# A change to a kernel

A Trainium2 kernel in raw Bass. Each change is traced through the code before it is run; then its result is given, and at the end why.

## The inputs

From the reference program:

~~~python
kernel_name = 'mk_adaln_d2_jaxref_r8_ca90e5'
~~~

The reference program's inputs, by name, type and shape:

~~~text
L0_attn_hidden_states: float32 [8, 256, 128]
L0_attn_Wq: float32 [128, 128]
L0_attn_bq: float32 [128]
L0_attn_Wv: float32 [128, 128]
L0_attn_bv: float32 [128]
L0_attn_anomaly_matrix: float32 [128, 128]
L0_ffn_router_w: float32 [128, 8]
L0_ffn_router_b: float32 [8]
L0_ffn_sw1: float32 [128, 256]
L0_ffn_sb1: float32 [256]
L0_ffn_sw2: float32 [256, 128]
L0_ffn_sb2: float32 [128]
L0_ffn_rw1: float32 [8, 128, 256]
L0_ffn_rb1: float32 [8, 256]
L0_ffn_rw2: float32 [8, 256, 128]
L0_ffn_rb2: float32 [8, 128]
L0_c: float32 [8, 128]
L0_wmod: float32 [128, 768]
L1_attn_Wq: float32 [128, 128]
L1_attn_bq: float32 [128]
L1_attn_Wk: float32 [128, 128]
L1_attn_bk: float32 [128]
L1_attn_Wv: float32 [128, 128]
L1_attn_bv: float32 [128]
L1_attn_temperature: float32 [16, 1, 1]
L1_ffn_gate_w: float32 [8, 128]
L1_ffn_w_gate: float32 [8, 128, 176]
L1_ffn_w_up: float32 [8, 128, 176]
L1_ffn_w_down: float32 [8, 176, 128]
L1_ffn_sw_gate: float32 [128, 176]
L1_ffn_sw_up: float32 [128, 176]
L1_ffn_sw_down: float32 [176, 128]
L1_ffn_shared_gate_w: float32 [1, 128]
L1_c: float32 [8, 128]
L1_wmod: float32 [128, 768]
~~~

## The kernel

This version passes the check below. Parts that the changes do not touch are left out, as marked.

~~~python
from contextlib import ExitStack
import concourse.bass as bass
from concourse import mybir
D = 128
B, S = 8, 256
TOK = B * S
NT = TOK // D
TPB = S // D
NP = B // 2
TPP = NT // NP
PT = TOK // NP
E = 8
H0 = 256
C0 = H0 // D
# ... lines 15 to 29 left out
def two_block_adaln(nc, a, out, scratch):
    fp32, fp32r = mybir.dt.float32, mybir.dt.float32r
    bf16, u32 = mybir.dt.bfloat16, mybir.dt.uint32
    ACT, ALU, AX = mybir.ActivationFunctionType, mybir.AluOpType, mybir.AxisListType
    with ExitStack() as ctx:
        def sb(name, shape, dt=fp32):
            return ctx.enter_context(nc.sbuf_tensor(name, shape, dt))
        def sem(name):
            return ctx.enter_context(nc.semaphore(name))
        X = sb("X", [128, NT, D])
# ... lines 40 to 45 left out
        with ExitStack() as early:
# ... lines 47 to 49 left out
            PRT = sb_early("PRT", [128, B, TPB, S])
            tqT = sb_early("tqT", [128, TOK])
            V = sb_early("V", [128, NT, D])
            w0q = sb_early("w0q", [128, D]); w0v = sb_early("w0v", [128, D]); w0a = sb_early("w0a", [128, D])
            b0v = sb_early("b0v", [128, D])
            mrow0 = sb_early("mrow0", [128, B, D])
# ... lines 56 to 59 left out
        ident = sb("ident", [128, 128])
        ones = sb("ones", [128, 128])
        iota = sb("iota", [128, E])
# ... lines 63 to 70 left out
        hidh = sb("hidh", [128, 3, PT], fp32r)
        hidl = sb("hidl", [128, 3, PT], fp32r)
        O = sb("O", [128, 2, GPB, S])
        def ex1(g, j):
            return EX[:, g % 4, j, :] if g % 4 < 3 else EX3[:, j, :]
        stage1 = tmp[:, :, :].rearrange("p r n -> p (r n)")[:, 0:FP]
# ... lines 77 to 83 stand in the diff
        rw1 = sb("rw1", [128, E + 1])
        WH = sb("WH", [128, 3 * FP], fp32r)
        WL = sb("WL", [128, 3 * FP], fp32r)
        wmod = sb("wmod", [128, 2, 6 * D])
        act_out = wmod[:, :, :].rearrange("p l n -> p (l n)").rearrange("p (r n) -> p r n", r=3)
        cT = sb("cT", [128, 2, B]); scT = sb("scT", [128, 2, B])
        G = sb("G", [128, GR, PT])
        mrow1 = sb("mrow1", [128, B, D])
        mcol = sb("mcol", [128, 2, 6, B])
        gtmc = sb("gtmc", [128, 2, B])
        st = sb("st", [128, NT, 6]); mv = sb("mv", [128, 4, NT, 2])
        ve = sb("ve", [128, 4, NT]); rstd = sb("rstd", [128, 4, NT])
# ... lines 96 to 102 stand in the diff
        lg = sb("lg", [128, RP, E + 1]); ld = sb("ld", [128, RP, E + 1]); ex = sb("ex", [128, RP, E + 1])
        nmr = sb("nmr", [128, RP]); top = sb("top", [128, RP, 8]); tix = sb("tix", [128, RP, 8], u32)
# ... lines 105 to 111 stand in the diff
        nm1 = sb("nm1", [128, 4, HPG, 2]); Z1 = sb("Z1", [128, 4, HPG, 2])
# ... lines 113 to 120 stand in the diff
                 "s0_ps", "nm0_ready", "p0_ready", "pt_ps", "pt_sb", "c0_ps", "c0_read", "x0_ready",
                 "w0_high", "w0_low", "zeroed", "stage_loaded", "w1_high", "w1_low",
# ... lines 123 to 127 left out
                 "o1_ready", "gated", "x1_ready", "v_step", "pool_const"]
        for k in range(4):
            names += [f"ve_ready{k}", f"rstd_ready{k}", f"xn_ready{k}", f"xt_ps{k}", f"xt_sb{k}"]
        s = {n: sem(n) for n in names}
        ld_x = [sem(f"ld_x{p}") for p in range(NP)]
        kv_out = [sem(f"kv_out{r}") for r in range(KVR)]
        kv_in = [sem(f"kv_in{p}") for p in range(NP)]
        ao_out = [sem(f"ao_out{b}") for b in range(B)]
# ... lines 136 to 141 stand in the diff
            return v.rearrange("(p n) -> p n", n=n)
        def tiles(p):
# ... lines 144 to 148 left out
        def cols(p):
            return slice(PT * p, PT * p + PT)
        def block0(i):
            return (i + E * C0) % STEPS0
# ... lines 153 to 157 left out
            return 1 if q < NP * E else len(experts_of(q - NP * E))
        def gates_loaded(q):
# ... lines 160 to 199 stand in the diff
            load(b1q[:, :], per_partition(a["L1_attn_bq"], 1), "ld_w1")
            load(b1k, a["L1_attn_bk"].partition_broadcast(128), "ld_w1")
            load(temp[:, :], a["tempT"], "ld_w1")
            load(rw1[:, 0:E], a["gate_wT"], "ld_r1")
            load(rw1[:, E:E + 1], a["shared_gateT"], "ld_r1")
            def load_experts_1(w):
                sp.wait_ge(s["zeroed"], w + 1)
                if w < 2:
                    routed, shared = (("L1_ffn_w_gate", "L1_ffn_sw_gate"), ("L1_ffn_w_up", "L1_ffn_sw_up"))[w]
                    sp.dma_start(stage1[:, 0:E * H1].rearrange("p (e i) -> p e i", e=E),
                                 a[routed].rearrange("e d i -> d e i")).then_inc(s["stage_loaded"], 16)
                    sp.dma_start(stage1[:, E * H1:F1], a[shared]).then_inc(s["stage_loaded"], 16)
                else:
# ... lines 213 to 217 left out
                    sp.dma_start(down[:, n, :], a["L1_ffn_sw_down"][0:D, :]).then_inc(s["stage_loaded"], 16)
                    sp.dma_start(down[0:H1 - D, n + 1, :], a["L1_ffn_sw_down"][D:H1, :]
                                 ).then_inc(s["stage_loaded"], 16)
            def gates_store(n):
                sp.wait_ge(s["wt_sb"], n + 1)
                sp.dma_start(scratch["gw"][n, 0:E + n // NP, :], WT[0:E + n // NP, n % 2, :]).then_inc(gw_out, 16)
            def gate_load(q):
# ... lines 225 to 228 left out
                if first:
                    sp.wait_ge(gw_out, 16 * (n + 1))
                if q >= GR:
                    sp.wait_ge(s["bc_read"], gates_used(q - GR))
# ... lines 233 to 242 left out
            def kv_store(p, part=None):
                for t in tiles(p) if part is None else tiles(p)[2 * part:2 * part + 2]:
                    sp.wait_ge(s["kvs_ready"], t + 1)
                    sp.dma_start(scratch["kv"][:, t * D:(t + 1) * D, :].rearrange("o p c -> p o c"),
                                 kvs[:, t % KVR, :, :].bitcast(fp32)).then_inc(kv_out[t % KVR], 16)
            def kv_load(p, heads=range(HPG)):
                for r in range(KVR):
                    sp.wait_ge(kv_out[r], 16 * TPP * (p + 1) // KVR)
                if p >= 2:
                    sp.wait_ge(s["s1_ps"], HPG * GPP * (p - 1))
# ... lines 253 to 259 left out
            def attention_out(b):
                sp.wait_ge(s["o1_ready"], GPB * (b + 1))
                for j in range(HPG):
                    dst = scratch["ao"][b * S:(b + 1) * S, :].rearrange(
                        "(g j d h) c -> j d g (h c)", j=HPG, d=DH, h=2)[j]
                    sp.dma_start(dst, O[32 * j:32 * j + DH, b % 2, :, :]).then_inc(ao_out[b], 16)
                sp.wait_ge(ao_out[b], 16 * HPG)
# ... lines 267 to 269 left out
            def store_rows(p):
                sp.wait_ge(s["z_read"], NP + p + 1)
                sp.dma_start(out.rearrange("(t p) d -> p t d", p=128)[:, TPP * p:TPP * p + TPP, :],
                             X[:, TPP * p:TPP * p + TPP, :]).then_inc(stored, 16)
# ... lines 274 to 317 left out
            sp.wait_ge(stored, 16 * NP)
        @block.gpsimd
        def _(pool):
# ... lines 321 to 327 stand in the diff
                nc.gpsimd.tensor_tensor(rstd[:, k, ts], ve[:, k, ts], mhalf[:, 0:TPP], ALU.pow
                                        ).then_inc(s[f"rstd_ready{k}"], 1)
            def norm(p):
                pool.wait_ge(s["ss_ready"], p + 1)
                ts = slice(TPP * p, TPP * p + TPP)
                nc.gpsimd.tensor_tensor(nrm[:, ts], ss[:, ts], phalf[:, 0:TPP], ALU.pow
                                        ).then_inc(s["nrm_ready"], 1)
            def add_attention0(b):
                pool.wait_ge(s["c0_read"], b + 1)
                ts = slice(TPB * b, TPB * b + TPB)
                nc.gpsimd.tensor_tensor(X[:, ts, :], X[:, ts, :], ctmp[:, b % 2, :, :], ALU.add
                                        ).then_inc(s["x0_ready"], 1)
            def low_weights(n):
                pool.wait_ge(s["w0_high"], n + 1)
                c = slice(4 * D * n, 4 * D * n + 4 * D)
                nc.gpsimd.tensor_tensor(WL[:, c], stage0[:, c], WH[:, c].bitcast(fp32), ALU.subtract
                                        ).then_inc(s["w0_low"], 1)
            def low_input(l, p):
                n = NP * l + p
                pool.wait_ge(s["xh_ready"], n + 1)
# ... lines 348 to 371 stand in the diff
                    pool.wait_ge(s["down_done"], u - 2)
                nc.gpsimd.tensor_tensor(hidl[:, u % 3, :], source, hidh[:, u % 3, :].bitcast(fp32), ALU.subtract
                                        ).then_inc(s["low_ready"], 1)
            for u in range(NP * STEPS0):
                p, i = divmod(u, STEPS0)
                low_part(u, act_out[:, u % 3, :] if i < C0 else hidf0[:, u % 4, :])
# ... lines 378 to 413 left out
            def attention_residual(b):
# ... lines 415 to 420 left out
                nc.gpsimd.tensor_tensor(X[:, ts, :], X[:, ts, :], AO[:, ts, :], ALU.add).then_inc(s["x1_ready"], 1)
# ... lines 422 to 451 left out
        def _(dve):
            v = nc.vector
            step = [0]
            def link(ins):
                step[0] += 1
                ins.then_inc(s["v_step"], 1)
                dve.wait_ge(s["v_step"], step[0])
            def guard(dst, gate, tmp):
                v.tensor_scalar(tmp, gate, 0.0, 2.0, ALU.is_ge, ALU.mult)
                link(v.scalar_tensor_tensor(out=gate, in0=gate, scalar=-1.0, in1=gate, op0=ALU.mult, op1=ALU.max))
                link(v.tensor_scalar(gate, gate, 0.25, None, ALU.max))
                return v.scalar_tensor_tensor(out=dst, in0=tmp, scalar=-1.0, in1=gate,
                                              op0=ALU.add, op1=ALU.mult)
            def pair(p):
                return slice(TPP * p, TPP * p + TPP)
            def ln_stats(k, p, half=None):
# ... lines 468 to 482 left out
            def ln_apply(k, p, half=None):
                dve.wait_ge(s[f"rstd_ready{k}"], p + 1)
                if k >= 1:
                    dve.wait_ge(s[f"xt_ps{k - 1}"], p + 1)
                for t in {None: tiles(p), 0: tiles(p)[0:2], 1: tiles(p)[2:4]}[half]:
                    last = v.tensor_scalar(SC[:, t, :], X[:, t, :], mv[:, k, t, 0:1],
                                           rstd[:, k, t:t + 1], ALU.subtract, ALU.mult)
                if half != 0:
                    last.then_inc(s[f"xn_ready{k}"], 1)
            def router_logits(l, p):
# ... lines 493 to 505 left out
            def router_weights(l, p, part):
# ... lines 507 to 555 left out
            def kv(*ts):
                for t in ts:
# ... lines 558 to 562 left out
                    v.tensor_tensor(kvf[:, t % 2, 0, :], ps[:, 0:D], b1v[:, :], ALU.add)
                    link(v.scalar_tensor_tensor(out=kvf[:, t % 2, 1, :], in0=ps[:, D:2 * D],
                                                scalar=temp[:, t % 2:t % 2 + 1], in1=b1kt[:, t % 2, :],
                                                op0=ALU.mult, op1=ALU.add))
                    link(v.tensor_copy(kvs[:, t % KVR, 0:4:2, :], kvf[:, t % 2, :, :]))
# ... lines 568 to 583 stand in the diff
            def norms(p):
                dve.wait_ge(s["nrm_ready"], p + 1)
                link(v.tensor_scalar(rn[:, pair(p)], nrm[:, pair(p)], 1e-9, None, ALU.add))
                link(v.reciprocal(rn[:, pair(p)], rn[:, pair(p)]))
                if p >= 2:
                    dve.wait_ge(s["rn_ps"], p - 1)
                v.tensor_tensor(dg[:, p % 2, :, :], ident[:, :].unsqueeze(1).broadcast_to([128, TPP, D]),
                                rn[:, pair(p)].unsqueeze(2).broadcast_to([128, TPP, D]), ALU.mult
                                ).then_inc(s["dg_ready"], 1)
            def unit_input(p):
                dve.wait_ge(s["rn_ps"], p + 1)
                v.tensor_tensor(XT[:, cols(p)], XT[:, cols(p)], P[:, bank_rn[p], :], ALU.mult
                                ).then_inc(s["xt_sb0"], 1)
            def values(p):
                dve.wait_ge(s["v0_ps"], p + 1)
                v.tensor_tensor(V[:, pair(p), :],
                                P[:, bank_v0[p], :].rearrange("p (t d) -> p t d", d=D),
                                b0v[:, :].unsqueeze(1).broadcast_to([128, TPP, D]), ALU.add).then_inc(s["v0_sb"], 1)
# ... lines 602 to 615 stand in the diff
                    t = TPB * b + i
                    last = v.scalar_tensor_tensor(out=ctmp[:, b % 2, i, :], in0=P[:, bank_c0(b), i * D:(i + 1) * D],
                                                  scalar=nz[:, t:t + 1], in1=mrow0[:, b, :],
                                                  op0=ALU.mult, op1=ALU.mult)
                last.then_inc(s["c0_read"], 1)
            def statistics0(p):
# ... lines 622 to 674 stand in the diff
                p, i = divmod(u, STEPS0)
                if i >= C0:
                    q = p * E + i // C0 - 1
# ... lines 678 to 681 left out
                    v.tensor_tensor(hidf0[:, u % 4, :], P[:, bank_up(u), :], G[:, q % GR, :],
                                    ALU.mult).then_inc(s["bc_read"], 1)
# ... lines 684 to 693 left out
                if p >= 1:
# ... lines 695 to 702 left out
                    if i == 17 and p == 1:
                        dve.wait_ge(s["ld_w1"], 16 * N_LD["ld_w1"])
# ... lines 705 to 711 left out
            def maxima(g, h):
                bank = bank_s1(g, 2 * h)
                dve.wait_ge(s["s1_ps"], HPG * g + 2 * h + 2)
                v.tensor_reduce(nm1[:, g % 4, 2 * h:2 * h + 2, :],
                                P[:, bank:bank + 2, :].rearrange("p j (h s) -> p (j h) s", h=2),
                                AX.X, ALU.max, negate=True).then_inc(s["nm1_ready"], 1)
# ... lines 718 to 767 left out
            for n in range(NP * C1):
# ... lines 769 to 778 left out
                v.tensor_tensor(hidf[:, n % 2, :], P[:, bank_u(n), :], G[:, q % GR, :],
                                ALU.mult).then_inc(s["bc_read"], 1)
# ... lines 781 to 787 left out
                if p in (0, 1) and i in (5, 7):
                    ln_stats(3, p + 2, i // 2 - 2)
# ... lines 790 to 796 left out
        @block.scalar
# ... lines 798 to 806 stand in the diff
                for h in range(2):
                    b = 2 * p + h
                    last = sc.activation(XT[:, b * S:(b + 1) * S], P[:, bank_xt0[p], h * S:(h + 1) * S],
                                         ACT.Identity, bias=mcol[:, 0, 0, b:b + 1], scale=mcol[:, 0, 1, b:b + 1])
                last.then_inc(s["hh_ready"], 1)
                act.wait_ge(s["hh_ready"], 2 * p + 1)
                sc.activation(HH[:, cols(p)], XT[:, cols(p)], ACT.Square).then_inc(s["hh_ready"], 1)
            def high_weights(n):
                c = slice(4 * D * n, 4 * D * n + 4 * D)
                sc.activation(WH[:, c], stage0[:, c], ACT.Copy).then_inc(s["w0_high"], 1)
            def queries0(p):
                act.wait_ge(s["q0_ps"], p + 1)
# ... lines 819 to 830 stand in the diff
                for h in range(2):
                    b = 2 * p + h
                    last = sc.activation(XT[:, b * S:(b + 1) * S], P[:, MISC, h * S:(h + 1) * S], ACT.Identity,
                                         bias=mcol[:, l, m, b:b + 1], scale=mcol[:, l, m + 1, b:b + 1])
                last.then_inc(s[f"xt_sb{k}"], 1)
            def high_input(l, p):
# ... lines 837 to 839 left out
                sc.activation(XH[:, p % 2, :], XT[:, cols(p)], ACT.Copy).then_inc(s["xh_ready"], 1)
            def router_exp(l, p):
                act.wait_ge(s["rd_ready"], NP * l + p + 1)
# ... lines 843 to 889 stand in the diff
                sc.activation(qT[:, cols(p)], P[:, MISC, :], ACT.Identity, bias=b1q[:, :]).then_inc(s["q1_sb"], 1)
            def high_part(u, source):
                if u >= 3:
                    act.wait_ge(s["down_done"], u - 2)
                sc.activation(hidh[:, u % 3, :], source, ACT.Copy).then_inc(s["high_ready"], 1)
            act.wait_ge(s["ld_b"], 16 * N_LD["ld_b"])
            act.wait_ge(s["ld_w1"], 16 * N_LD["ld_w1"])
            def high0(u):
                p, i = divmod(u, STEPS0)
                if i >= C0:
                    act.wait_ge(s["bc_read"], p * E * C0 + i - C0 + 1)
# ... lines 901 to 904 left out
            for u in range(NP * STEPS0):
# ... lines 906 to 908 left out
                if i < C0 and p >= 1:
                    act.wait_ge(s["low_ready"], (p - 1) * STEPS0 + C0)
                sc.activation(act_out[:, u % 3, :] if i < C0 else P[:, bank_up(u), :], P[:, bank_up(u), :], ACT.Gelu,
                              bias=ub0[:, e, c:c + 1]).then_inc(s["act_ready"], 1)
# ... lines 913 to 956 left out
            def high1(n):
                act.wait_ge(s["bc_read"], NP * E * C0 + n + 1)
                high_part(base + n, hidf[:, n % 2, :])
            for n in range(NP * C1):
# ... lines 961 to 966 left out
                sc.activation(act_out[:, n % 3, :], P[:, bank_g(n), :], ACT.Silu).then_inc(s["gact_ready"], 1)
# ... lines 968 to 982 left out
        def _(pe):
            mm = nc.tensor.matmul
            reader = {}
            def claim(bank, who, value):
                if bank in reader:
                    pe.wait_ge(*reader[bank])
                reader[bank] = (s[who], value)
            def split_mm(bank, w, m, xh, xl, start, stop):
# ... lines 991 to 1001 stand in the diff
                pe.wait_ge(s[f"xn_ready{k}"], p + 1)
                claim(bank, f"xt_sb{k}", p + 1)
                for i, t in enumerate(tiles(p)):
                    last = nc.tensor.transpose(P[:, bank, i * D:(i + 1) * D], SC[:, t, :], ident[:, :])
                last.then_inc(s[f"xt_ps{k}"], 1)
# ... lines 1007 to 1019 stand in the diff
                pe.wait_ge(s["hh_ready"], 2 * p + 2)
                claim(bank_ss[p], "ss_ready", p + 1)
                for i, t in enumerate(tiles(p)):
                    last = mm(P[:, bank_ss[p], i:i + 1], HH[:, t * D:(t + 1) * D], ones[:, 0:1], start=True, stop=True)
                last.then_inc(s["ss_ps"], 1)
            def norms(p):
                pe.wait_ge(s["dg_ready"], p + 1)
                claim(bank_rn[p], "xt_sb0", p + 1)
                mm(P[:, bank_rn[p], :], ones[:, :], dg[:, p % 2, :, :].rearrange("p t d -> p (t d)"),
                   start=True, stop=True).then_inc(s["rn_ps"], 1)
            def project_q0(p):
                pe.wait_ge(s["xt_sb0"], p + 1)
                claim(bank_q0[p], "q0_sb", p + 1)
                mm(P[:, bank_q0[p], :], w0q[:, :], XT[:, cols(p)], start=True, stop=True).then_inc(s["q0_ps"], 1)
            def project_v0(p):
                claim(bank_v0[p], "v0_sb", p + 1)
                for i, t in enumerate(tiles(p)):
                    last = mm(P[:, bank_v0[p], i * D:(i + 1) * D], XT[:, t * D:(t + 1) * D], w0v[:, :],
                              start=True, stop=True)
                last.then_inc(s["v0_ps"], 1)
            def anomaly_queries(p):
                pe.wait_ge(s["q0_sb"], p + 1)
                claim(bank_tq[p], "tq_sb", p + 1)
                mm(P[:, bank_tq[p], :], w0a[:, :], qT[:, cols(p)], start=True, stop=True).then_inc(s["tq_ps"], 1)
            def scores0(b):
                pe.wait_ge(s["tq_sb"], b // 2 + 1)
# ... lines 1046 to 1051 left out
            def transpose_numerators(b):
                pe.wait_ge(s["p0_ready"], TPB * (b + 1))
                claim(bank_pt(b), "pt_sb", b + 1)
                for j in range(TPB):
                    for i in range(TPB):
                        last = nc.tensor.transpose(P[:, bank_pt(b), j * S + i * D:j * S + (i + 1) * D],
                                                   PR[:, TPB * b + i, j * D:(j + 1) * D], ident[:, :])
                last.then_inc(s["pt_ps"], 1)
            def context0(b):
                pe.wait_ge(s["pt_sb"], b + 1)
                pe.wait_ge(s["v0_sb"], b // 2 + 1)
                claim(bank_c0(b), "c0_read", b + 1)
                for i in range(TPB):
                    for j in range(TPB):
                        last = mm(P[:, bank_c0(b), i * D:(i + 1) * D], PRT[:, b, j, i * D:(i + 1) * D],
                                  V[:, TPB * b + j, :], start=(j == 0), stop=(j == TPB - 1))
                last.then_inc(s["c0_ps"], 1)
# ... lines 1069 to 1092 left out
            def project_q(p):
                pe.wait_ge(s["xt_sb2"], p + 1)
                claim(MISC, "q1_sb", p + 1)
                mm(P[:, MISC, :], w1q[:, :], XT[:, cols(p)], start=True, stop=True).then_inc(s["q1_ps"], 1)
            def project_kv(n):
                claim(bank_kv(n), "kvs_ready", 2 * n + 2)
                for i in range(2):
                    t = 2 * n + i
                    last = mm(P[:, bank_kv(n), i * 2 * D:(i + 1) * 2 * D], XT[:, t * D:(t + 1) * D],
# ... lines 1102 to 1153 stand in the diff
            pe.wait_ge(s["ld_w1"], 16 * N_LD["ld_w1"])
            def down0(u):
# ... lines 1156 to 1158 left out
                if i == 0:
                    claim(bank_y0[p], "y_sb", p + 1)
                pe.wait_ge(s["high_ready"], u + 1)
                pe.wait_ge(s["low_ready"], u + 1)
                last = split_mm(bank_y0[p], (STEPS0 + block0(i)) * D, D, hidh[:, u % 3, :], hidl[:, u % 3, :],
                                i == 0, i == STEPS0 - 1)
# ... lines 1165 to 1171 stand in the diff
                    pe.wait_ge(s["xl_ready"], p + 1)
                if i < C0:
                    claim(bank_up(u), "act_ready", u + 1)
                else:
                    claim(bank_up(u), "bc_read", p * E * C0 + i - C0 + 1)
# ... lines 1177 to 1229 left out
            for g in range(NG):
# ... lines 1231 to 1243 left out
                if g == 9:
                    pe.wait_ge(s["ld_r1"], 16 * N_LD["ld_r1"])
# ... lines 1246 to 1294 left out
                    tokens_back(1, p - 1)
# ... lines 1296 to 1309 stand in the diff
bank_y1 = [5, 4, 5, 4]
# ... lines 1311 to 1314 left out
def bank_s0(b):
    return b % 2
def bank_pt(b):
    return 2 + b % 2
# ... lines 1319 to 1331 left out
def kernel(**inputs):
# ... lines 1333 to 1344 left out
    put("ub0T", ub.reshape((E + 1) * C0, D).T)
# ... lines 1346 to 1348 left out
    put("ident", np.eye(128, dtype=np.float32))
    put("iota", np.arange(E, dtype=np.float32))
    nc = bacc.Bacc("TRN2", target_bir_lowering=False, num_devices=1, dynamic_dma_scratch_size=8192)
    aps = {n: nc.dram_tensor(f"in_{n}", v.shape, mybir.dt.float32, kind="ExternalInput").ap()
# ... lines 1353 to 1358 stand in the diff
    r = run(nc, [{f"in_{n}": v for n, v in arrays.items()}], core_ids=[0])
    return r.results[0]["out"].reshape(B, S, D)
~~~

## The check

Each version is built for the chip and then run in the instruction-level simulator with its race detector on. The run must end, and the outputs must be finite and agree with the reference within bounds. A version can fail by a data race, a semaphore race, a deadlock, NaN or inf, wrong values, a read of memory that it has not written, or a refusal by the build. The simulator fills memory that was never written with NaN and refuses most reads of bytes that still belong to an earlier tile.

## Change 1, to the kernel above

~~~diff
--- before.py
+++ after.py
@@ -77,7 +77,7 @@
         b0q = sb("b0q", [128, 1])
         rw0 = sb("rw0", [128, E]); rb0 = sb("rb0", [128, E])
         ub0 = sb("ub0", [128, E + 1, C0]); sb2 = sb("sb2", [128, 1])
-        db0 = sb("db0", [E, D])
+        db0 = sb("db0", [128, D])
         w1q = sb("w1q", [128, D]); w1vk = sb("w1vk", [128, 2 * D]); b1q = sb("b1q", [128, 1])
         b1v = sb("b1v", [128, D]); b1kt = sb("b1kt", [128, 2, D])
         temp = sb("temp", [128, 2])
@@ -96,7 +96,7 @@
         mhalf = sb("mhalf", [128, NT]); phalf = sb("phalf", [128, NT])
         dg = tmp[:, 0:4:3, :].rearrange("p r (t d) -> p r t d", d=D); ss = sb("ss", [128, NT]); nrm = sb("nrm", [128, NT])
         rn = sb("rn", [128, NT])
-        nm0 = sb("nm0", [128, NT]); nms0 = sb("nms0", [128, NT]); Z0 = sb("Z0", [128, NT])
+        nm0 = sb("nm0", [128, NT]); warm = sb("warm", [128, 1]); gr = sb("gr", [B, 2 * D]); grt = sb("grt", [B, 2 * D]); Z0 = sb("Z0", [128, NT])
         nz = sb("nz", [128, NT])
         ctmp = tmp[:, 1, :].rearrange("p (r t d) -> p r t d", r=2, d=D)
         RP = 2 * TPP
@@ -105,7 +105,7 @@
         tif = sb("tif", [128, RP, 2]); tden = sb("tden", [128, RP]); trc = sb("trc", [128, RP])
         tw = sb("tw", [128, RP, 2]); oh = sb("oh", [128, RP, 2, E])
         W = sb("W", [128, RP, E + 1]); res = sb("res", [128, RP, E + 1])
-        WT = sb("WT", [E + 1, 2, PT])
+        WT = sb("WT", [128, 2, PT])
         kvf = sb("kvf", [128, 2, 2, D])
         b1k = kvf[:, 0, 0, :]
         kvs = sb("kvs", [128, KVR, 4, D], fp32r)
@@ -113,8 +113,8 @@
         rz1 = sb("rz1", [128, 4, HPG, 2])
         qs4 = sb("qs4", [128, 2, HPG, 2, HPG, DH])
         P = ctx.enter_context(nc.psum_tensor("P", [128, 8, PT], fp32))
-        names = ["ld_c", "ld_b", "ld_w0", "ld_f0", "ld_w1", "ld_r1", "ld_m1", "silu_done",
-                 "mod_ps", "mod_sb", "mod_done", "gates_ready", "gate_ps", "gate_sb",
+        names = ["ld_c", "ld_i", "ld_mod", "ld_b", "ld_w0", "ld_v0", "ld_f0", "ld_w1", "ld_r1", "silu_done",
+                 "mod_ps", "mod_sb", "mod_done", "gates_ready", "gate_ps", "gate_sb", "rows_ready", "rows_out", "wt_clear",
                  "ss_ps", "ss_ready",
                  "hh_ready", "nrm_ready", "dg_ready", "rn_ps",
                  "q0_ps", "q0_sb", "v0_ps", "v0_sb", "tq_ps", "tq_sb",
@@ -136,6 +136,7 @@
         ao_in = [sem(f"ao_in{b}") for b in range(B)]
         stored = sem("stored")
         gw_out = sem("gw_out")
+        mrow_in = [sem(f"mrow_in{l}") for l in range(2)]
         gate_in = [sem(f"gate_in{r}") for r in range(GR)]
         block = ctx.enter_context(nc.Block())
         def per_partition(v, n):
@@ -160,40 +161,51 @@
             return 16 * sum(gate_loads(m) for m in range(q % GR, q + 1, GR))
         def gates_used(q):
             return C0 * (q + 1) if q < NP * E else NP * E * C0 + q - NP * E + 1
-        N_LD = {"ld_c": 3, "ld_m1": 2, "ld_b": 5, "ld_w0": 7, "ld_f0": 4, "ld_w1": 6, "ld_r1": 2}
+        N_LD = {"ld_c": 3, "ld_i": 1, "ld_mod": 2, "ld_b": 7, "ld_w0": 3, "ld_v0": 2, "ld_f0": 4, "ld_w1": 6, "ld_r1": 2}
         @block.sync
         def _(sp):
             def load(dst, src, name):
                 sp.dma_start(dst, src).then_inc(s[name], 16)
-            for p in range(NP):
+            def load_x(p):
                 sp.dma_start(X[:, TPP * p:TPP * p + TPP, :],
                              a["x"].rearrange("(t p) d -> p t d", p=128)[:, TPP * p:TPP * p + TPP, :]
                              ).then_inc(ld_x[p], 16)
-                if p == 0:
-                    load(cT[:, 0, :], a["c0T"], "ld_c")
-                    load(wmod[:, 0, :], a["L0_wmod"], "ld_c")
-                    load(ident[:, :], a["ident"], "ld_c")
-                if p == 1:
-                    load(cT[:, 1, :], a["c1T"], "ld_m1")
-                    load(wmod[:, 1, :], a["L1_wmod"], "ld_m1")
-            load(iota[:, :], a["iota"].partition_broadcast(128), "ld_b")
-            load(rb0[:, :], a["L0_ffn_router_b"].partition_broadcast(128), "ld_b")
-            load(ub0[:, :, :], a["ub0T"].rearrange("p (e c) -> p e c", c=C0), "ld_b")
-            load(sb2[:, :], per_partition(a["L0_ffn_sb2"], 1), "ld_b")
-            load(db0[:, :], a["L0_ffn_rb2"], "ld_b")
+            load_x(0)
+            load(cT[:, 0, :], a["c0T"], "ld_c")
+            load(cT[:, 1, :], a["c1T"], "ld_c")
+            load(wmod[:, 0, 0:2 * D], a["L0_wmod"][:, 0:2 * D], "ld_c")
+            load(ident[:, :], a["ident"], "ld_i")
+            load_x(1)
+            load(wmod[:, 0, 2 * D:6 * D], a["L0_wmod"][:, 2 * D:6 * D], "ld_mod")
+            load_x(2)
+            load(wmod[:, 1, :], a["L1_wmod"], "ld_mod")
             load(w0q[:, :], a["WqT0"], "ld_w0")
-            load(w0v[:, :], a["WvT0"], "ld_w0")
+            load(b0q[:, :], per_partition(a["L0_attn_bq"], 1), "ld_w0")
             load(w0a[:, :], a["L0_attn_anomaly_matrix"], "ld_w0")
-            load(b0q[:, :], per_partition(a["L0_attn_bq"], 1), "ld_w0")
-            load(b0v[:, :], a["L0_attn_bv"].partition_broadcast(128), "ld_w0")
-            load(rw0[:, :], a["L0_ffn_router_w"], "ld_w0")
-            load(b1v[:, :], a["L1_attn_bv"].partition_broadcast(128), "ld_w0")
+            load_x(3)
+            load(w0v[:, :], a["WvT0"], "ld_v0")
+            load(b0v[:, :], a["L0_attn_bv"].partition_broadcast(128), "ld_v0")
             ups = stage0[:, 0:STEPS0 * D].rearrange("p (e h) -> p e h", e=E + 1)
             downs = stage0[:, STEPS0 * D:].rearrange("p (e c d) -> p e c d", e=E + 1, c=C0)
             load(ups[:, 0:E, :], a["L0_ffn_rw1"].rearrange("e d h -> d e h"), "ld_f0")
             load(ups[:, E, :], a["L0_ffn_sw1"], "ld_f0")
             load(downs[:, 0:E, :, :], a["L0_ffn_rw2"].rearrange("e (c p) d -> p e c d", p=128), "ld_f0")
             load(downs[:, E, :, :], a["L0_ffn_sw2"].rearrange("(c p) d -> p c d", p=128), "ld_f0")
+            load(rw0[:, :], a["L0_ffn_router_w"], "ld_b")
+            load(b1v[:, :], a["L1_attn_bv"].partition_broadcast(128), "ld_b")
+            load(iota[:, :], a["iota"].partition_broadcast(128), "ld_b")
+            load(rb0[:, :], a["L0_ffn_router_b"].partition_broadcast(128), "ld_b")
+            load(ub0[:, :, :], a["ub0T"].rearrange("p (e c) -> p e c", c=C0), "ld_b")
+            load(sb2[:, :], per_partition(a["L0_ffn_sb2"], 1), "ld_b")
+            sp.wait_ge(s["pool_const"], 4)
+            load(db0[0:E, :], a["L0_ffn_rb2"], "ld_b")
+            sp.wait_ge(s["rows_ready"], 1)
+            sp.dma_start(scratch["gr"].rearrange("l b d -> b l d"), gr[:, :].rearrange("b (l d) -> b l d", l=2)
+                         ).then_inc(s["rows_out"], 16)
+            sp.wait_ge(s["rows_out"], 16)
+            for l, dst in ((0, mrow0), (1, mrow1)):
+                sp.dma_start(dst[:, :, :].rearrange("p b d -> p (b d)"),
+                             scratch["gr"][l].rearrange("b d -> (b d)").partition_broadcast(D)).then_inc(mrow_in[l], 16)
             load(w1q[:, :], a["L1_attn_Wq"], "ld_w1")
             load(w1vk[:, 0:D], a["L1_attn_Wv"], "ld_w1")
             load(w1vk[:, D:2 * D], a["L1_attn_Wk"], "ld_w1")
@@ -321,7 +333,8 @@
             nc.gpsimd.memset(mhalf[:, :], -0.5).then_inc(s["pool_const"], 1)
             nc.gpsimd.memset(phalf[:, :], 0.5).then_inc(s["pool_const"], 1)
             nc.gpsimd.memset(ones[:, :], 1.0).then_inc(s["pool_const"], 1)
-            pool.wait_ge(s["pool_const"], 3)
+            nc.gpsimd.memset(db0[:, :], 0.0).then_inc(s["pool_const"], 1)
+            pool.wait_ge(s["pool_const"], 4)
             def root(k, p):
                 pool.wait_ge(s[f"ve_ready{k}"], p + 1)
                 ts = slice(TPP * p, TPP * p + TPP)
@@ -348,24 +361,27 @@
                 nc.gpsimd.tensor_tensor(XL[:, p % 2, :], XT[:, cols(p)], XH[:, p % 2, :].bitcast(fp32), ALU.subtract
                                         ).then_inc(s["xl_ready"], 1)
             root(0, 0)
+            nc.gpsimd.memset(WT[:, :, :], 0.0).then_inc(s["wt_clear"], 1)
             root(0, 1)
+            norm(0)
             root(0, 2)
-            norm(0)
+            norm(1)
             root(0, 3)
-            for p in range(1, NP):
-                norm(p)
-            for n in range(3):
-                low_weights(n)
+            norm(2)
+            low_weights(0)
+            norm(3)
+            low_weights(1)
+            low_weights(2)
             for b in range(B):
-                if b == B - 3:
+                add_attention0(b)
+                if b == 1:
+                    root(1, 0)
+                if b == 3:
+                    root(1, 1)
+                if b < 6:
+                    low_weights(3 + b)
+                if b == 4:
                     low_input(0, 0)
-                if b + 3 <= B:
-                    low_weights(b + 3)
-                add_attention0(b)
-                if b == 2:
-                    root(1, 0)
-                if b == 4:
-                    root(1, 1)
             def low_part(u, source):
                 pool.wait_ge(s["high_ready"], u + 1)
                 if u >= 3:
@@ -568,16 +584,23 @@
                     v.tensor_tensor(kvs[:, t % KVR, 1:4:2, :], kvf[:, t % 2, :, :],
                                     kvs[:, t % KVR, 0:4:2, :].bitcast(fp32), ALU.subtract
                                     ).then_inc(s["kvs_ready"], 1)
-            def modulation(l):
-                dve.wait_ge(s["mod_ps"], l + 1)
-                v.tensor_copy(mcol[:, l, :, :], P[:, bank_mod[l], 0:6 * B].rearrange("p (m b) -> p m b", m=6)
+            def modulation(k):
+                l, m0, m1 = ((0, 0, 2), (0, 2, 6), (1, 0, 6))[k]
+                dve.wait_ge(s["mod_ps"], k + 1)
+                v.tensor_copy(mcol[:, l, m0:m1, :], P[:, bank_mod[k], 0:(m1 - m0) * B].rearrange("p (m b) -> p m b", b=B)
                               ).then_inc(s["mod_sb"], 1)
-                dve.wait_ge(s["mod_sb"], l + 1)
-                for m in (1, 4):
+                dve.wait_ge(s["mod_sb"], k + 1)
+                for m in ((1,), (4,), (1, 4))[k]:
                     last = v.tensor_scalar(mcol[:, l, m, :], mcol[:, l, m, :], 1.0, None, ALU.add)
                 last.then_inc(s["mod_done"], 1)
-                guard(mcol[:, l, 2:6:3, :], mcol[:, l, 2:6:3, :], gtmc[:, :, :]).then_inc(s["gates_ready"], 1)
-                dve.wait_ge(s["gates_ready"], l + 1)
+                if k >= 1:
+                    guard(mcol[:, l, 5, :], mcol[:, l, 5, :], gtmc[:, 0, :]).then_inc(s["gates_ready"], 1)
+                    dve.wait_ge(s["gates_ready"], k)
+            def gate_rows():
+                dve.wait_ge(s["gate_ps"], 1)
+                v.tensor_copy(gr[:, :], P[0:B, BANK_ROWS, 0:2 * D]).then_inc(s["gate_sb"], 1)
+                dve.wait_ge(s["gate_sb"], 1)
+                guard(gr[:, :], gr[:, :], grt[:, :]).then_inc(s["rows_ready"], 1)
             def squares_sum(p):
                 dve.wait_ge(s["ss_ps"], p + 1)
                 v.tensor_copy(ss[:, pair(p)], P[:, bank_ss[p], 0:TPP]).then_inc(s["ss_ready"], 1)
@@ -602,14 +625,14 @@
             def maxima0(b):
                 dve.wait_ge(s["s0_ps"], b + 1)
                 ts = slice(TPB * b, TPB * b + TPB)
-                link(v.reduce_max(nm0[:, ts], P[:, bank_s0(b), :].rearrange("p (i t) -> p i t", i=TPB), AX.X))
-                v.tensor_scalar(nms0[:, ts], nm0[:, ts], -(D ** -0.5), None, ALU.mult).then_inc(s["nm0_ready"], 1)
+                v.tensor_reduce(nm0[:, ts], P[:, bank_s0(b), :].rearrange("p (i t) -> p i t", i=TPB),
+                                AX.X, ALU.max, negate=True).then_inc(s["nm0_ready"], 1)
             def context0(b):
                 dve.wait_ge(s["c0_ps"], b + 1)
                 ts = slice(TPB * b, TPB * b + TPB)
                 link(v.reciprocal(nz[:, ts], Z0[:, ts]))
                 link(v.tensor_tensor(nz[:, ts], nz[:, ts], nrm[:, ts], ALU.mult))
-                dve.wait_ge(s["gate_sb"], 2)
+                dve.wait_ge(mrow_in[0], 16)
                 if b >= 2:
                     dve.wait_ge(s["x0_ready"], b - 1)
                 for i in range(TPB):
@@ -622,53 +645,57 @@
                 dve.wait_ge(ld_x[p], 16)
                 ln_stats(0, p)
             statistics0(0)
+            modulation(0)
             ln_apply(0, 0)
             statistics0(1)
-            modulation(0)
+            modulation(1)
             ln_apply(0, 1)
+            squares_sum(0)
             statistics0(2)
-            squares_sum(0)
+            norms(0)
             ln_apply(0, 2)
-            norms(0)
+            unit_input(0)
+            squares_sum(1)
             statistics0(3)
-            squares_sum(1)
+            norms(1)
             ln_apply(0, 3)
-            unit_input(0)
-            norms(1)
             squares_sum(2)
-            dve.wait_ge(s["ld_w0"], 16 * N_LD["ld_w0"])
+            modulation(2)
+            gate_rows()
+            dve.wait_ge(s["ld_v0"], 16 * N_LD["ld_v0"])
             values(0)
-            unit_input(1)
-            squares_sum(3)
-            norms(2)
-            norms(3)
-            values(1)
-            for b in range(B + 4):
+            for b in range(B + 2):
                 if b < B:
                     maxima0(b)
                 if b == 0:
+                    unit_input(1)
+                    norms(2)
+                    squares_sum(3)
+                if b == 1:
+                    values(1)
                     unit_input(2)
-                    modulation(1)
                 if b == 2:
+                    norms(3)
+                if b == 3:
                     unit_input(3)
-                if b in (3, 4):
-                    values(b - 1)
-                if b >= 4:
-                    context0(b - 4)
+                if b == 5:
+                    ln_apply(1, 0)
+                if b in (4, 6):
+                    values(b // 2)
+                if b == 7:
+                    dve.wait_ge(s["ld_b"], 16 * N_LD["ld_b"])
+                    router_logits(0, 0)
+                if b == 8:
+                    router_weights(0, 0, 0)
+                    router_weights(0, 0, 1)
+                if b == 9:
+                    router_weights(0, 0, 2)
+                if b >= 2:
+                    context0(b - 2)
+                if b == 4:
+                    ln_stats(1, 0)
                 if b == 6:
-                    ln_stats(1, 0)
-                if b == 7:
-                    ln_apply(1, 0)
-                if b == 3:
-                    dve.wait_ge(s["ld_b"], 16 * N_LD["ld_b"])
-                if b == 8:
                     ln_stats(1, 1)
-                if b == 9:
-                    router_logits(0, 0)
-                if b >= 10:
-                    router_weights(0, 0, 2 * b - 20)
-                    if b == 10:
-                        router_weights(0, 0, 1)
             ln_apply(1, 1)
             dve.wait_ge(s["x0_ready"], B)
             for u in range(NP * STEPS0):
@@ -798,9 +825,9 @@
         def _(act):
             sc = nc.scalar
             act.wait_ge(s["ld_c"], 16 * N_LD["ld_c"])
-            sc.activation(scT[:, 0, :], cT[:, 0, :], ACT.Silu).then_inc(s["silu_done"], 1)
-            act.wait_ge(s["ld_m1"], 16 * N_LD["ld_m1"])
-            sc.activation(scT[:, 1, :], cT[:, 1, :], ACT.Silu).then_inc(s["silu_done"], 1)
+            sc.activation(scT[:, :, :], cT[:, :, :], ACT.Silu).then_inc(s["silu_done"], 1)
+            act.wait_ge(s["pool_const"], 3)
+            sc.activation(warm[:, :], ones[:, 0:1], ACT.Exp)
             def modulate0(p):
                 act.wait_ge(s["xt_ps0"], p + 1)
                 act.wait_ge(s["mod_done"], 1)
@@ -819,12 +846,7 @@
                 sc.activation(qT[:, cols(p)], P[:, bank_q0[p], :], ACT.Identity, bias=b0q[:, :]).then_inc(s["q0_sb"], 1)
             def anomaly_queries(p):
                 act.wait_ge(s["tq_ps"], p + 1)
-                sc.activation(tqT[:, cols(p)], P[:, bank_tq[p], :], ACT.Copy).then_inc(s["tq_sb"], 1)
-            def gate_rows(h):
-                act.wait_ge(s["gate_ps"], h + 1)
-                sc.activation((mrow0, mrow1)[h // 2][:, 4 * (h % 2):4 * (h % 2) + 4, :],
-                              P[:, bank_gate[h], :].rearrange("p (b d) -> p b d", d=D), ACT.Copy
-                              ).then_inc(s["gate_sb"], 1)
+                sc.activation(tqT[:, cols(p)], P[:, bank_tq[p], :], ACT.Copy, scale=D ** -0.5).then_inc(s["tq_sb"], 1)
             def modulate(k, p):
                 l, m = ((0, 3), (1, 0), (1, 3))[k - 1]
                 act.wait_ge(s[f"xt_ps{k}"], p + 1)
@@ -843,47 +865,41 @@
                 sc.activation(ex[:, half(p), 0:E + l], ld[:, half(p), 0:E + l], ACT.Exp).then_inc(s["rex_ready"], 1)
             def weights_out(l, p):
                 n, n9 = NP * l + p, E + l
+                act.wait_ge(s["wt_clear"], 1)
                 act.wait_ge(s["wt_ps"], n + 1)
                 sc.activation(WT[0:n9, p % 2, :], P[0:n9, MISC, :], ACT.Copy).then_inc(s["wt_sb"], 1)
-            for p in range(NP):
-                modulate0(p)
+            modulate0(0)
+            modulate0(1)
+            modulate0(2)
             act.wait_ge(s["ld_w0"], 16 * N_LD["ld_w0"])
             queries0(0)
-            act.wait_ge(s["ld_f0"], 16 * N_LD["ld_f0"])
-            high_weights(0)
-            high_weights(1)
+            modulate0(3)
             anomaly_queries(0)
-            queries0(1)
-            high_weights(2)
-            for b in range(B + 3):
-                if b == 1:
-                    anomaly_queries(1)
+            for b in range(B + 1):
                 if b < B:
                     act.wait_ge(s["nm0_ready"], b + 1)
                     for i in range(TPB):
                         t = TPB * b + i
                         sc.activation(PR[:, t, :], P[:, bank_s0(b), i * S:(i + 1) * S], ACT.Exp,
-                                      bias=nms0[:, t:t + 1], scale=D ** -0.5,
-                                      accum_out=Z0[:, t:t + 1]).then_inc(s["p0_ready"], 1)
-                if b in (1, 3):
-                    queries0(2 + b // 2)
-                if b in (0, 1):
-                    gate_rows(b)
+                                      bias=nm0[:, t:t + 1], accum_out=Z0[:, t:t + 1]).then_inc(s["p0_ready"], 1)
+                if b in (0, 2, 4):
+                    queries0(1 + b // 2)
+                if b in (1, 3, 5):
+                    anomaly_queries(1 + b // 2)
                 if b == 6:
-                    gate_rows(2)
-                    gate_rows(3)
-                if b in (2, 4):
-                    anomaly_queries(1 + b // 2)
-                if b + 3 <= B:
-                    high_weights(b + 3)
-                if 2 <= b < B + 2:
-                    act.wait_ge(s["pt_ps"], b - 1)
-                    sc.activation(PRT[:, b - 2, :, :], P[:, bank_pt(b - 2), :].rearrange("p (j q) -> p j q", j=TPB),
-                                  ACT.Copy).then_inc(s["pt_sb"], 1)
-                if b == 8:
                     modulate(1, 0)
                     high_input(0, 0)
-                if b == 10:
+                if b >= 1:
+                    act.wait_ge(s["pt_ps"], b)
+                    sc.activation(PRT[:, b - 1, :, :], P[:, bank_pt(b - 1), :].rearrange("p (j q) -> p j q", j=TPB),
+                                  ACT.Copy).then_inc(s["pt_sb"], 1)
+                if b == 0:
+                    act.wait_ge(s["ld_f0"], 16 * N_LD["ld_f0"])
+                if b < B:
+                    high_weights(b)
+                if b == 1:
+                    high_weights(B)
+                if b == 8:
                     router_exp(0, 0)
             def queries_out(p):
                 act.wait_ge(s["q1_ps"], p + 1)
@@ -991,11 +1007,14 @@
                 mm(P[:, bank, :], WH[:, w:w + m], xh, start=start, stop=False)
                 mm(P[:, bank, :], WL[:, w:w + m], xh, start=False, stop=False)
                 return mm(P[:, bank, :], WH[:, w:w + m], xl, start=False, stop=stop)
-            def modulation(l):
-                pe.wait_ge(s["silu_done"], l + 1)
-                claim(bank_mod[l], "mod_sb", l + 1)
-                for m in range(6):
-                    last = mm(P[:, bank_mod[l], m * B:(m + 1) * B], wmod[:, l, m * D:(m + 1) * D],
+            def modulation(k):
+                l, m0, m1 = ((0, 0, 2), (0, 2, 6), (1, 0, 6))[k]
+                pe.wait_ge(s["silu_done"], 1)
+                if k >= 1:
+                    pe.wait_ge(s["ld_mod"], 16 * N_LD["ld_mod"])
+                claim(bank_mod[k], "mod_sb", k + 1)
+                for m in range(m0, m1):
+                    last = mm(P[:, bank_mod[k], (m - m0) * B:(m - m0 + 1) * B], wmod[:, l, m * D:(m + 1) * D],
                               scT[:, l, :], start=True, stop=True)
                 last.then_inc(s["mod_ps"], 1)
             def transpose_tokens(k, p, bank):
@@ -1007,13 +1026,11 @@
             def transpose0(p):
                 transpose_tokens(0, p, bank_xt0[p])
                 reader[bank_xt0[p]] = (s["hh_ready"], 2 * p + 1)
-            def gate_rows(h):
-                pe.wait_ge(s["gates_ready"], h // 2 + 1)
-                claim(bank_gate[h], "gate_sb", h + 1)
-                for i in range(4):
-                    last = mm(P[:, bank_gate[h], i * D:(i + 1) * D],
-                              mcol[:, h // 2, 2, 4 * (h % 2) + i:4 * (h % 2) + i + 1].broadcast_to([128, 128]),
-                              ident[:, :], start=True, stop=True)
+            def gate_rows():
+                claim(BANK_ROWS, "gate_sb", 1)
+                for l in range(2):
+                    last = mm(P[0:B, BANK_ROWS, l * D:(l + 1) * D], scT[:, l, :], wmod[:, l, 2 * D:3 * D],
+                              start=True, stop=True)
                 last.then_inc(s["gate_ps"], 1)
             def squares_sum(p):
                 pe.wait_ge(s["pool_const"], 3)
@@ -1102,52 +1119,49 @@
                               w1vk[:, :], start=True, stop=True)
                 last.then_inc(s["kv_ps"], 1)
             modulation(0)
+            pe.wait_ge(s["ld_i"], 16 * N_LD["ld_i"])
             transpose0(0)
+            modulation(1)
+            squares_sum(0)
             transpose0(1)
-            squares_sum(0)
-            transpose0(2)
+            modulation(2)
+            gate_rows()
             norms(0)
             squares_sum(1)
-            transpose0(3)
+            transpose0(2)
             pe.wait_ge(s["ld_w0"], 16 * N_LD["ld_w0"])
             project_q0(0)
             squares_sum(2)
+            anomaly_queries(0)
+            transpose0(3)
+            pe.wait_ge(s["ld_v0"], 16 * N_LD["ld_v0"])
             project_v0(0)
             norms(1)
-            anomaly_queries(0)
-            squares_sum(3)
-            project_q0(1)
-            project_v0(1)
-            modulation(1)
-            for b in range(B + 3):
+            for b in range(B + 2):
                 if b < B:
                     scores0(b)
                 if b == 0:
-                    anomaly_queries(1)
-                    norms(2)
+                    squares_sum(3)
+                if b in (0, 2, 4):
+                    project_q0(1 + b // 2)
+                if b in (1, 3, 5):
+                    anomaly_queries(1 + b // 2)
                 if b == 1:
-                    project_q0(2)
-                    norms(3)
-                if b in (0, 1):
-                    gate_rows(b)
+                    project_v0(1)
                 if b == 6:
-                    gate_rows(2)
-                    gate_rows(3)
-                if b == 2:
+                    project_v0(3)
+                if 1 <= b < B + 1:
+                    transpose_numerators(b - 1)
+                if b in (1, 3):
+                    norms(2 + b // 2)
+                if b == 4:
                     project_v0(2)
-                if b == 3:
-                    project_q0(3)
-                if 2 <= b < B + 2:
-                    transpose_numerators(b - 2)
-                if b in (2, 4):
-                    anomaly_queries(1 + b // 2)
-                if b == 3:
-                    project_v0(3)
-                if b >= 3:
-                    context0(b - 3)
-                if b == 8:
+                if b >= 2:
+                    context0(b - 2)
+                if b == 5:
                     transpose_tokens(1, 0, MISC)
-                if b == 9:
+                if b == 6:
+                    pe.wait_ge(s["ld_b"], 16 * N_LD["ld_b"])
                     route(0, 0)
             pe.wait_ge(s["w0_low"], -(-STEPS0 // 4))
             pe.wait_ge(s["ld_b"], 16 * N_LD["ld_b"])
@@ -1165,7 +1179,7 @@
                 last.then_inc(s["down_done"], 1)
                 if i == C0:
                     pe.wait_ge(s["wt_sb"], p + 1)
-                    mm(P[:, bank_y0[p], :], db0[:, :], WT[0:E, p % 2, :], start=False, stop=False)
+                    mm(P[:, bank_y0[p], :], db0[:, :], WT[:, p % 2, :], start=False, stop=False)
             for u in range(NP * STEPS0):
                 p, i = divmod(u, STEPS0)
                 if i == 0:
@@ -1296,14 +1310,14 @@
             for n in range(NP * C1 - LAG, NP * C1):
                 down1(n)
             tokens_back(1, NP - 1)
-bank_xt0 = [4, 5, 6, 7]
-bank_ss = [0, 1, 2, 3]
-bank_rn = [4, 5, 6, 5]
-bank_q0 = [0, 1, 7, 5]
-bank_v0 = [2, 3, 6, 7]
-bank_tq = [4, 5, 7, 6]
-bank_mod = [0, 2]
-bank_gate = [7, 4, 6, 7]
+bank_xt0 = [4, 5, 6, 5]
+bank_ss = [2, 1, 2, 2]
+bank_rn = [7, 7, 7, 6]
+bank_q0 = [4, 4, 6, 7]
+bank_v0 = [3, 5, 6, 6]
+bank_tq = [6, 6, 7, 7]
+bank_mod = [0, 1, 3]
+BANK_ROWS = 0
 MISC = 7
 BANK_C1 = 6
 bank_y0 = [5, 6, 5, 6]
@@ -1353,6 +1367,7 @@
            for n, v in arrays.items()}
     out = nc.dram_tensor("out", (TOK, D), mybir.dt.float32, kind="ExternalOutput").ap()
     scratch = {"kv": nc.dram_tensor("kv_parts", (4, TOK, D), mybir.dt.float32, kind="Internal").ap(),
+               "gr": nc.dram_tensor("gate_cols", (2, B, D), mybir.dt.float32, kind="Internal").ap(),
                "gw": nc.dram_tensor("gate_rows", (2 * NP, E + 1, PT), mybir.dt.float32, kind="Internal").ap(),
                "ao": nc.dram_tensor("attention_rows", (TOK, D), mybir.dt.float32, kind="Internal").ap()}
     two_block_adaln(nc, aps, out, scratch)
~~~

### Trace

1. The hunks, in order.
- `db0` grows to [128, D]; `nms0` goes; `warm`, `gr`, `grt` come; `WT` grows to [128, 2, PT].
- Semaphores: `ld_m1` goes; `ld_i`, `ld_mod`, `ld_v0`, `rows_ready`, `rows_out`, `wt_clear`, `mrow_in` come.
- SP: new `N_LD` and load order; `gr` goes to `scratch["gr"]` and is broadcast into `mrow0`, `mrow1`.
- Pool: memsets of `db0` and `WT`; new order.
- DVE: `modulation(k)` in three parts, `gate_rows`, negated maxima, `context0` waits `mrow_in[0]`, new order.
- ACT: one Silu, the `warm` Exp, scale moved to `tqT`, `gate_rows` removed, `wt_clear` wait, new order.
- PE: three-part `modulation`, `gate_rows` into `BANK_ROWS`, new order, the `db0` matmul over 128 rows.
- New bank tables; scratch `gr`.

2. Load counts. `ld_c`: cT twice, wmod, 3. `ld_i` 1, `ld_mod` 2, `ld_w0` 3, `ld_v0` 2, `ld_f0` 4. `ld_b`: rw0, b1v, iota, rb0, ub0, sb2, db0, 7. All equal `N_LD`. `rw0` is covered by the PE wait on `ld_b` before `route(0, 0)`.

3. `db0` and `WT`. SP waits `pool_const` 4 before `load(db0[0:E, :])`, so the memset completes first. `WT`: ACT waits `wt_clear` before its copy; PE reads after `wt_sb`. Row 8 holds 0 in layer 0 and meets a zero row of `db0`. The sum is unchanged.

4. Partial waits on `pool_const`. It now receives four increments, yet PE `squares_sum` and ACT wait for 3. Can the `db0` memset supply the third? All four are Pool memsets over all 128 partitions, and the Trainium skill, "PSUM — Partial Sum Buffer", gives the GpSimd queue as strict FIFO. Each core finishes `ones` before `db0`, so 3 means `ones` is written. `warm` has no reader and carries no hazard.

5. PE `modulation(0)` reads `wmod[:, 0, 0:2D]` behind `silu_done`, which follows ACT's `ld_c` 48. Parts 1 and 2 and `gate_rows` follow `ld_mod` 32. `gate_rows` has M = 8, N = 128, output at partition 0: legal. Columns `l * D` to `(l + 1) * D` of `gr` row b equal the old column `mcol[:, l, 2, b]`, since `gate_rows` forms the same product of `scT` and `wmod` with the operands swapped. `guard` on [8, 256] keeps its links; DVE waits `gate_sb` before it.

6. Cycle check across engines at the start. DVE `modulation(0)` needs PE `modulation(0)`, which needs only `silu_done`, from ACT behind the `ld_c` loads. DVE `modulation(1)` needs PE past `transpose0(0)`, fed by `ln_apply(0, 0)` earlier on DVE. PE `squares_sum(1)` claims bank 1 from `mod_sb` 2, given. PE `anomaly_queries(0)` claims bank 6 from `hh_ready` 5: ACT `modulate0(2)` needs `transpose0(2)`, issued earlier. PE `project_v0(0)` claims bank 3 from `mod_sb` 3: DVE reaches `modulation(2)` after `squares_sum(2)`, whose PE side is earlier. PE `scores0(0)` on bank 0 follows `gate_sb` 1, from DVE `gate_rows`; its claim line is left out. No cycle in this stretch.

7. The loop, b = 0 to 3. PE b=0: `squares_sum(3)` on bank 2 needs `ss_ready` 3; `project_q0(1)` needs `unit_input(1)`, DVE b=0, fed by `norms(1)`. PE b=1: `transpose_numerators(0)` claims bank 2 from `ss_ready` 4, DVE b=0; `norms(2)` bank 7 needs `xt_sb0` 2. PE b=2: `project_q0(2)` needs `unit_input(2)`, DVE b=1, after `values(1)`; both PE sides are at b=1. PE b=3: `anomaly_queries(2)` claims bank 7 from `xt_sb0` 3; `norms(3)` claims bank 6 from `q0_sb` 3 and needs `dg_ready` 4 from DVE b=2. DVE b=2 `context0(0)` needs PE b=2 and `mrow_in[0]`, which depends only on `rows_ready`. These waits all resolve.

8. b = 4 to 9. PE b=4: `project_q0(3)` needs `unit_input(3)` (DVE b=3) and `tq_sb` 3 (ACT b=3); `project_v0(2)` claims bank 6 from `xt_sb0` 4. PE b=5: `transpose_tokens(1, 0, MISC)` claims bank 7 from `tq_sb` 4; ACT b=5 needs `maxima0(5)` only. `ln_apply(1, 0)` needs `root(1, 0)`; Pool reaches it after `add_attention0(1)` and `low_weights(3)`, which needs ACT b=3. PE b=6 `route(0, 0)` follows ACT b=6 `modulate(1, 0)`, which needs `maxima0(6)` and nothing later on PE. `low_input(0, 0)` sits before `add_attention0(5)`; DVE waits `x0_ready` 6 only at b=9. PE `context0(4)` at b=6 needs `v0_sb` 3 (DVE b=4); `context0(6)` needs `v0_sb` 4 (DVE b=6). No deadlock shows. `bank_c0` and `route` are left out.

9. `w0_high` counting. ACT order is high_weights 0, 1, 8, 2, 3, ..., 7, because `if b == 1: high_weights(B)` follows `high_weights(1)`. Increments: chunk 0 gives 1, chunk 1 gives 2, chunk 8 gives 3, chunk 2 gives 4, and chunk n (2 to 7) gives n + 2. `low_weights(n)` does `pool.wait_ge(s["w0_high"], n + 1)` and reads `WH[:, c]` for chunk n. For n = 0 and 1 the values 1 and 2 are right. For n = 2 the value 3 is met by chunk 8, while chunk 2 is written by ACT at the end of b=2.

10. Does another wait order ACT's chunk 2 before Pool's `low_weights(2)`? Pool's earlier waits are `root(0, ·)`, `norm(3)` and `w0_high` up to 3. `norm(3)` waits `ss_ready` 4, set by DVE at b=0, which depends on ACT only up to `modulate0(3)` and `anomaly_queries(0)`. `w0_high` 3 orders ACT up to the end of b=1. ACT then waits `nm0_ready` 3, runs two Exp, `queries0(2)` and waits `pt_ps` 2 before `high_weights(2)`. Nothing holds Pool for that, and nothing holds ACT's write for Pool's read. The read of `WH[:, 1024:1536]` by Pool and its write by ACT are unordered on every schedule.

11. The later chunks. `low_weights(3)` waits 4, which means chunk 2. It follows `add_attention0(0)`, which needs `pt_sb` 1 only, so chunk 3 (ACT b=3) is also unordered. The same one-short count holds through n = 7; n = 8 waits 9 and is safe. If Pool runs ahead, it reads `WH` bytes no printed line has written, as `WH` is first written by `high_weights`; whether it overlays the `early` tensors is not shown.

12. Remaining places. The scale on `tqT` with `bias=nm0` negated gives exp(s·c − max·c), as before; `negate=True` on `tensor_reduce` with a PSUM input is a legal VectorE read. A Copy with an immediate scale fits `func(scale * in + bias)`. The removed ACT `gate_rows` took `gate_sb` 4 with it; the reader of `mrow1` is left out, and no printed line waits on `mrow_in[1]`. `gate_sb` now tops out at 1, so an unseen wait above that would hang, later. The waits of `modulate(k, p)` on `mod_done`, now three increments, are left out.

13. Weighing. The certain fault is the pair in step 10: `low_weights(2)` against `high_weights(2)`, met around ACT b=1, ahead of any use of `mrow1`. The timing favours Pool reading first, so the simulator may name it a read of unwritten memory; the accesses themselves are a write and a read that no semaphore orders. The forecast is a failure by data race on `WH`, with an unwritten read as the second possibility.

Verdict before the run: it fails with a data race (chance of passing: 4 in 100).

### Result

The version read memory that it had not written, or went out of bounds.

~~~text
RuntimeError: Attempt to read data for sbuf tensor WH (id: 47) accessed memory that's uninitialized
~~~

## Trying a fix

Steps 9 to 11 found this: the message's uninitialized `WH` (id 47) fits `low_weights(2)`, whose count 3 is met by chunk 8 instead of chunk 2. Chunk 8 must be counted last. Step 12's unwaited `mrow_in[1]` is mended too.

~~~diff
--- before.py
+++ after.py
@@ -698,4 +698,5 @@
                     ln_stats(1, 1)
             ln_apply(1, 1)
+            dve.wait_ge(mrow_in[1], 16)
             dve.wait_ge(s["x0_ready"], B)
             for u in range(NP * STEPS0):
@@ -898,5 +899,5 @@
                 if b < B:
                     high_weights(b)
-                if b == 1:
+                if b == B - 1:
                     high_weights(B)
                 if b == 8:
~~~

ACT now writes chunks 0 to 8 in order, so count n + 1 means chunk n. Pool is held longer: `low_weights(7)` needs ACT b=7, and `low_input(0, 0)` follows it. No printed wait closes a cycle, unless the left-out `route` needs `xl_ready`. The `mrow_in[1]` wait depends only on `rows_ready`. An unseen `gate_sb` wait above 1 or another reader of `mrow1` remains a risk. Chance of passing: 70 in 100.

The patched version passed the check.

The pass confirms that chunk 8 issued last cures the unwritten read; the patched version was not run on a chip. The early placement of chunk 8 at b=1 is given up. The `mrow_in[1]` wait guesses at left-out readers of `mrow1` and was never tested alone: no message called for it. `mrow_in` is new in the change, so no left-out line waits for it; whether some other wait already ordered the readers is not shown. The forecast's `route` and `gate_sb` doubts, also about left-out lines, did not stop this run.

## Why change 1 failed

The rule comes from the code: `low_weights(n)` waits for a bare count, so the count names chunk n only if ScalarE writes the chunks of `WH` in ascending order. Before the change the wait was the same, and `high_weights(b + 3)` after chunks 0 to 2 kept that order.

A chip could be harmed (not run): the Trainium skill, "Trainium Architecture — The Big Picture", says engines synchronize only through semaphores, so `WL` can be computed from stale `WH` and feed `split_mm`.

The trace in hindsight. Steps 9 and 10 found the cause, and their counts hold. Step 13 chose the wrong class: "The timing favours Pool reading first ... the accesses themselves are a write and a read that no semaphore orders." It ranked a race report first and the unwritten read second, although its own first clause has the read come first. The printed code pointed the other way: Pool waits for little more than `w0_high` 3, while ScalarE has most of iteration b=2 before `high_weights(2)`, and step 11 had noted that no printed line writes `WH` earlier. The check lists a read of unwritten memory as a failure of its own.

Five smaller slips change nothing. In step 8, `low_weights(3)` "needs ACT b=3" is wrong for the failing version: it waits `w0_high` 4, which chunk 2 gives at the end of ScalarE's b=2, as steps 9 and 11 say. In the patched version it does need b=3. In step 11, `add_attention0(0)` "needs `pt_sb` 1 only" omits `mrow_in[0]`; `p0_ready` 4, which PE's `transpose_numerators(1)` waits for, already precedes `pt_sb` 1 on ScalarE. In step 8, "ACT b=5 needs `maxima0(5)` only" omits `tq_ps` 4. Step 12 says that the waits of `modulate(k, p)` on `mod_done` are left out; the function is printed whole, its head in the diff (lines 819 to 830) and its body in the listing, and it waits only for `xt_ps`. Step 7 and the text before the fix's run let `mrow_in` depend only on `rows_ready`; SP also waits for `pool_const` 4 before that, which Pool's opening memsets give.

To carry over. When a change reorders the producers behind a counting semaphore, list the increments in issue order and match each wait value to the chunk it must stand for. If the reader released early touches bytes whose first write is still several waits away, expect a read of unwritten memory before a race report.
